# A change to a kernel

A Trainium2 kernel in raw Bass. Each change is traced through the code before it is run; then its result is given, and at the end why.

## The inputs

The reference program's inputs, by name, type and shape:

~~~text
x: float32 [8, 256, 512]
ctx_2048: float32 [8, 256, 512]
L0_xattn_Wq: float32 [512, 512]
L0_xattn_Wk: float32 [128, 512]
L0_xattn_Wv: float32 [128, 512]
L0_xattn_Wfc: float32 [512, 512]
L0_xattn_bfc: float32 [512]
L0_ffn_gate_weight: float32 [8, 512]
L0_ffn_gate_w: float32 [8, 352, 512]
L0_ffn_up_w: float32 [8, 352, 512]
L0_ffn_down_w: float32 [8, 512, 352]
L0_ffn_sh_gate_w: float32 [704, 512]
L0_ffn_sh_up_w: float32 [704, 512]
L0_ffn_sh_down_w: float32 [512, 704]
~~~

## The kernel

This version passes the check below. Parts that the changes do not touch are left out, as marked.

~~~python
from contextlib import ExitStack
import concourse.bass as bass
from concourse import mybir
F32 = mybir.dt.float32
BF16 = mybir.dt.bfloat16
I32 = mybir.dt.int32
F16 = mybir.dt.float16
ALU = mybir.AluOpType
ACT = mybir.ActivationFunctionType
AX = mybir.AxisListType
P = 128
D = 512
# ... lines 13 to 28 left out
NF = len(FT)
FP = NF * P
# ... lines 31 to 57 left out
PA, PB, PC = SH * EARLY, SLOTS, SH * (TILES - EARLY)
def build(nc, x, ctxT, wqT, wkvT, wfcT, bfc, gwT, wgu, wdn, out):
    def dram(name, shape, dt=F32):
        return nc.dram_tensor(name, shape, dt, kind="Internal").ap()
    q_parts = dram("q_parts", (2, KD, BLOCKS, P, BT), F16)
    k_parts = dram("k_parts", (2, BLOCKS, P, BT), F16)
# ... lines 64 to 68 left out
    xnT_dram = dram("xnT_dram", (TILES, P, 2 * D), F16)
# ... lines 70 to 74 left out
    with ExitStack() as ctx:
# ... lines 76 to 87 left out
        weights16 = weights[:].bitcast(F16)
# ... lines 89 to 99 left out
        at = 0
        q_st = [words(at + s * q_words, q_words).bitcast(F16).rearrange("p (g h t) -> p g h t", g=MG, h=HH) for s in range(4)]
# ... lines 102 to 108 left out
        at = DN0 + (NE - HELD) * DN_W
        KV_0 = at
        k_st = [words(at + s * k_words, k_words).bitcast(F16).rearrange("p (g t) -> p g t", g=MG) for s in range(4)]
# ... lines 112 to 115 left out
        xnT = [words(at + s * KD * BT, KD * BT).bitcast(F16).rearrange("p (s k t) -> p s k t", s=2, k=KD) for s in range(2)]
# ... lines 117 to 120 left out
        at = P1_0
# ... lines 122 to 126 left out
        wq16 = wq_words.bitcast(F16).rearrange("p (s k n) -> p s k n", s=2, k=KD)
        at += KD * D
        parts = [words(at + s * BT, BT).bitcast(F16).rearrange("p (s t) -> p s t", s=2) for s in range(3)]
# ... lines 130 to 137 left out
        at = P3_0
# ... lines 139 to 147 left out
        rows = sb("rows", [P, 8 * D])
# ... lines 149 to 203 left out
        nm = [rows[0:NM, 4 * D + s * P:4 * D + (s + 1) * P].bitcast(F16)
# ... lines 205 to 209 left out
        ln16 = [zero_row[:].bitcast(F16), ln16_sb[:].bitcast(F16)]
# ... lines 211 to 213 left out
        first_xT = [a.bitcast(F16) for a in a_in[0:2]]
        xT = [x.bitcast(F16) for x in xT]
        late_xT = [x.bitcast(F16) for x in tok_in]
# ... lines 217 to 220 left out
        h_sb = [sb(f"h{i}", [P, FP]) for i in range(2)]
        h16 = [h[:].bitcast(F16).rearrange("p (s f) -> p s f", s=2) for h in h_sb]
        silu_out = [h[:].rearrange("p (s f) -> p s f", s=2)[:, :, 0:F // 2] for h in h_sb]
        def two_parts(bank_):
            return bank_[:, 0:F].rearrange("p (s f) -> p s f", s=2)
        hT = [sb(f"hT{i}", [P, 2, NF, P], F16) for i in range(2)]
        route = sb("route", [P, 3, TILES, NE])
        logits, score, pos = route[:, 0], route[:, 1], route[:, 2]
        ident16 = tri[:].bitcast(F16)[:, 0:P]
# ... lines 230 to 246 left out
        lane_iota, tok_id = spare[:, 0:P // 2].bitcast(F16), spare[:, P // 2:P // 2 + TILES]
# ... lines 248 to 252 left out
        lane_hot = rows[:, 4 * D:8 * D].bitcast(F16).rearrange("p (n l) -> p n l", l=P)
        block_tok = [a.bitcast(F16)[:, 0:TILES * SLOTS].rearrange("p (t m) -> p t m", m=SLOTS)
# ... lines 255 to 262 left out
        y_factor, h_high, h_cut = sem("y_factor"), sem("h_high"), sem("h_cut")
        hT_ld = [sem(f"hT_ld{s}") for s in range(2)]
# ... lines 265 to 314 left out
        dn_done, y_evac = sem("dn_done"), sem("y_evac")
# ... lines 316 to 323 left out
        B0, C0 = PA, PA + PB
        GU_BANKS = [(0, 1), (2, 3)]
        Y_BANKS = [4, 5]
        last_hT = [bank[6 + a].bitcast(F16)[:, 0:FP].rearrange("p (j t) -> p j t", j=NF) for a in range(2)]
        XT_BANK, FIRST_ROWS = 7, 4
        TOTAL = PA + PB + PC
# ... lines 330 to 333 left out
        def shared_inv(c):
            return w_inv[:, NE + c:NE + c + 1]
        block = ctx.enter_context(nc.Block())
        @block.sync
        def _(sp):
# ... lines 339 to 498 left out
            def h_rows(w):
                s = w % 2
                sp.wait_ge(h_cut, w + 1)
                if w >= 2:
                    sp.wait_ge(dn_done, w - 1)
                sp.dma_start(hT[s][:].rearrange("p a j t -> p (a j) t"), h_sb[s][:].bitcast(F16),
                             transpose=True).then_inc(hT_ld[s], 16)
            store_lnT(TILES - 2, 0)
            h_rows(0)
# ... lines 508 to 513 left out
                sp.dma_start(xT[s], tile_of(xnT_dram, t)).then_inc(sx_ld[s], 16)
            def load_res_x2(t, s):
                sp.dma_start(tok_in[s], tile_of(x2_dram, t)).then_inc(x2_ld[s], 16)
            def store_base(t, s):
                sp.wait_ge(y_evac, 2 * t + 2)
                sp.dma_start(tile_of(x2_dram, t), tok_in[s]).then_inc(base_st[s], 16)
            for t in range(2):
                load_shared(t + 2, t)
            for w in range(B0):
                t, c = w // 2, w % 2
                if c == 1 and 2 <= t < EARLY - 2:
                    sp.wait_ge(u_ready, w + 1)
                    load_shared(t + 2, t % 2)
                if w >= 4 and c == 0:
                    store_base(t - 2, t % 2)
                if w > 0:
                    h_rows(w)
                if w == 1:
                    for s in range(2):
                        load_res_x2(s, s)
                    sp.wait_ge(dn_cut, SH)
                if w == 2:
                    sp.wait_ge(gu_cut, CUTS - HELD)
                    sp.wait_ge(gu_cut_v, HELD)
                    sp.wait_ge(fc_ready, TILES)
                    sp.wait_ge(xb_done, TILES)
                if w == 6:
                    sp.wait_ge(u_ready, 4)
                if 1 <= w < 8:
                    load_down(w - 1)
                if w == 2 * (EARLY - 3) + 1:
                    sp.wait_ge(table_ready, 1)
                    load_down(NE - 1)
                if w >= 5 and c == 1 and t < EARLY:
                    sp.wait_ge(base_st[t % 2], 16 * ((t - 2) // 2 + 1))
                    load_res_x2(t, t % 2)
            def load_late(m, s):
                sp.dma_start(late_xT[s], tile_of(xnT_dram, m + EARLY)).then_inc(lx_ld[s], 16)
            def store_slots(n, s):
                sp.wait_ge(y_evac, B0 + 1 + n)
                sp.dma_start(tile_of(slot_y_tiles, n), mid[s]).then_inc(y_st[s], 16)
            def load_res(t, q):
                sp.dma_start(res_out[q], tile_of(x2_dram, t)).then_inc(cx2_ld[q % 4], 16)
            def store_out(t, done, q):
                sp.wait_ge(out_done, done + 1)
                sp.dma_start(tile_of(out_tiles, t), gather_2[q]).then_inc(out_st[q % 4], 16)
            def slot_rows(m, s):
                sp.wait_ge(xt_ready, m + 1)
                sp.wait_ge(u_ready, B0 + m - 1)
                sp.dma_start(xT[s].rearrange("p (k t) -> p k t", t=P), x16[s], transpose=True).then_inc(sx_ld[s], 16)
            for w in range(B0, C0):
                if w == B0:
                    store_base(EARLY - 2, 0)
                h_rows(w)
                if w == B0 + 1:
                    store_base(EARLY - 1, 1)
                if w >= B0 + 2:
                    store_slots(w - B0 - 2, w % 2)
                m = w - B0 + 3
                if FIRST_ROWS <= m < SLOTS:
                    slot_rows(m, m % 2)
                if m == SLOTS + 1:
                    for s in range(2):
                        sp.wait_ge(sx_ld[s], SX_SEEN + 16 * len(range(FIRST_ROWS + s, SLOTS, 2)))
                        load_late(s, s)
            def store_pair(m, side):
                store_out(m + side * EARLY, late_done(m) if side else early_done(m), 2 * m + side)
            def load_pair(m, side):
                if m < EARLY:
                    load_res(m + side * EARLY, 2 * m + side)
            for w in range(C0, TOTAL):
                m, c = (w - C0) // 2, (w - C0) % 2
                if c == 0 and m >= 2:
                    store_pair(m - 2, 1)
                    if m < EARLY - 1:
                        load_pair(m, 1)
                if c == 1 and m + 2 < EARLY:
                    sp.wait_ge(u_ready, w + 1)
                    load_late(m + 2, m % 2)
                if c == 1 and 1 <= m < EARLY - 1:
# ... lines 594 to 601 stand in the diff
                    store_pair(2, 0)
                    load_pair(4, 0)
                if m == 0:
                    store_slots(w - B0 - 2, w % 2)
                    if c == 1:
                        for first in range(2):
                            for side in range(2):
                                load_pair(first, side)
            store_pair(EARLY - 1, 0)
            store_pair(EARLY - 2, 1)
            sp.wait_ge(y_evac, TOTAL)
            sp.dma_start(tile_of(out_tiles, TILES - 1), gather_2[TILES - 1]).then_inc(out_st[3], 16)
            for q in range(4):
                sp.wait_ge(out_st[q], OUT_SEEN[q] + 16 * EARLY // 2)
        @block.gpsimd
        def _(pool):
            def select(out_, pattern, op, base_, mult_):
                nc.gpsimd.affine_select(out=out_, in_=out_, compare_op=op, fill=0.0, base=base_,
                                        pattern=pattern, channel_multiplier=mult_).then_inc(pstep, 1)
            for s in range(2):
                nc.gpsimd.memset(h_sb[s][:], 0.0)
            nc.gpsimd.memset(zero_row[:], 0.0).then_inc(consts, 1)
            nc.gpsimd.memset(ident[:], 1.0)
            nc.gpsimd.memset(tri[:], 1.0)
            nc.gpsimd.memset(lower[:], 1.0)
            nc.gpsimd.memset(ones[:], 1.0).then_inc(pstep, 1)
            pool.wait_ge(pstep, 1)
            select(ident[:], [[-1, P]], ALU.is_equal, 0, 1)
            select(tri[:], [[1, P]], ALU.is_gt, 0, -1)
            select(lower[:], [[1, NE // 2], [-1, NE // 2]], ALU.is_gt, 0, 0)
            nc.gpsimd.iota(iota_f[:], [[1, SLOTS + 1]], base=0, channel_multiplier=0,
                           allow_small_or_imprecise_dtypes=True).then_inc(pstep, 1)
            pool.wait_ge(pstep, 5)
            nc.gpsimd.engine_nop().then_inc(consts, 1)
            for n in range(BLOCKS):
                nc.gpsimd.memset(v_res[n], 0.0).then_inc(v_ones, 1)
                pool.wait_ge(v_ones, 2 * n + 1)
                nc.gpsimd.memset(v_res[n][:, :, :, HD:HD + 1], 1.0).then_inc(v_ones, 1)
            pool.wait_ge(v_ones, 2 * BLOCKS)
            pool.wait_ge(ln_done, 2 * TPB)
            for s in range(4):
                for side in range(SIDES):
                    nc.gpsimd.memset(k_st[s][SIDE * side + SIDE // 2:SIDE * (side + 1)], ONE).then_inc(kones, 1)
            pool.wait_ge(kones, 4 * SIDES)
            for n in range(2, BLOCKS):
                pool.wait_ge(ln_scales, n - 1)
                for a in range(TPB):
                    nc.gpsimd.tensor_scalar(x_in[n % 3][:, a, :], x_in[n % 3][:, a, :], mvs[n % 2][:, a, 0:1],
                                            rstds[n % 2][:, a:a + 1], ALU.subtract, ALU.mult).then_inc(ln_pool, 1)
            cut_order = list(range(2 * HELD, CUTS)) + list(range(2 * HELD))
            def load_cut(c):
                h = cut_order[c]
                nc.gpsimd.dma_start(stage_p2[c % 2], wgu[h // 2, :, h % 2 * HALF:(h % 2 + 1) * HALF]).then_inc(gu_ld[c % 2], 16)
            def load_held(h):
                nc.gpsimd.dma_start(stage_p3[h % 3], wgu[h // 2, :, h % 2 * HALF:(h % 2 + 1) * HALF]).then_inc(gu_ld[h % 3], 16)
            def scaled_weights(c):
                return stage_p2[c % 2] if c < CUTS_P2 else stage_p3[(c - CUTS_P2) % 3], w_scale[:, cut_order[c] // 2:cut_order[c] // 2 + 1]
            def scale_weights(c):
                stage, scale = scaled_weights(c)
                pool.wait_ge(gu_first, c + 1)
                nc.gpsimd.tensor_tensor(stage, stage, scale.broadcast_to([P, HALF]), ALU.mult).then_inc(gu_scaled, 1)
            def pool_cuts(c):
                return c + 1 if c < CUTS_P2 else CUTS_P2 + (c - CUTS_P2) // 2 + 1
            def second_part(c):
                stage, _ = scaled_weights(c)
                high, low = cut_place(cut_order[c])
                pool.wait_ge(gu_scaled, pool_cuts(c))
                nc.gpsimd.tensor_tensor(low, stage, high, ALU.subtract).then_inc(gu_cut, 1)
                pool.wait_ge(gu_cut, pool_cuts(c))
            def cut_weights(c):
                stage, scale = scaled_weights(c)
                high, _ = cut_place(cut_order[c])
                pool.wait_ge(gu_ld[c % 2], 16 * (c // 2 + 1))
                nc.gpsimd.tensor_tensor(high, stage, scale.broadcast_to([P, HALF]), ALU.mult).then_inc(gu_first, 1)
                scale_weights(c)
                second_part(c)
                if c + 2 < CUTS_P2:
                    load_cut(c + 2)
            pool.wait_ge(kq_ready, KQ * BLOCKS)
            pool.wait_ge(scale_done, 1)
# ... lines 682 to 747 left out
            for q in range(2 * EARLY):
# ... lines 749 to 751 left out
                elif q > 0:
                    pool.wait_ge(u_ready, C0 + 2 + q)
# ... lines 754 to 758 left out
        def _(act):
# ... lines 760 to 882 left out
                nc.scalar.activation(cut_place(h)[0], stage_p3[h % 3], ACT.Copy,
                                     scale=w_scale[:, h // 2:h // 2 + 1]).then_inc(gu_first, 1)
            for t in range(2, TILES):
                lnt_out(t - 2, t % 2, t // 2 - 1)
                if t + 1 < TILES:
                    ot_evac(t + 1, (t + 1) % 2)
                std2(t)
                if t >= 3:
                    gate_out(t - 3, (t - 3) % 2)
                if t - 2 < 2 * HELD:
                    first_part(t - 2)
                if t == 2:
                    act.wait_ge(scale_done, 2)
                if 2 * HELD + 2 <= t < 2 * HELD + 2 + SH:
                    e = NE + t - 2 * HELD - 2
                    dn_first(e, [dn_raw(e % 3)])
            def silu(w, par, n, inv):
                act.wait_ge(g_ready, w + 1)
                if not (isinstance(w, int) and w < 2):
                    act.wait_ge(hT_ld[par], n * 16)
                nc.scalar.activation(silu_out[par], two_parts(bank[GU_BANKS[par][0]]), ACT.Silu, scale=inv).then_inc(sil_done, 1)
            def square(w, par):
                act.wait_ge(h_raw, w + 1)
                nc.scalar.activation(bank[GU_BANKS[par][0]][:, 0:F], bank[GU_BANKS[par][1]][:, 0:F], ACT.Square,
                                     accum_out=h_sum[:, par:par + 1]).then_inc(h_square, 1)
            def hidden_high(w, par):
                act.wait_ge(h_factor, w + 1)
                nc.scalar.activation(h16[par][:, 0, 0:F], bank[GU_BANKS[par][1]][:, 0:F], ACT.Copy,
                                     scale=h_scale[:, par:par + 1]).then_inc(h_high, 1)
            def cut_down(e):
                if e == 0:
                    act.wait_ge(dn_ld, 16 * (NE - 3))
                else:
                    act.wait_ge(dn_cut, SH + e)
                if e == 5:
                    act.wait_ge(dn_ld_late, 32)
                if e == NE - 1:
                    act.wait_ge(dn_ld_last, FC_SEEN + 48)
                dn_first(e, [dn_raw(e + 1)] if e < NE - 1 else [zero_row[:], ln16_sb[:], dn_tail[:]])
            def unit(w, par, n, inv, between=None):
                silu(w, par, n, inv)
                if between is not None:
                    between()
                square(w, par)
                hidden_high(w, par)
            gate_out(TILES - 3, 1)
            lnt_out(TILES - 2, 0, TILES // 2 - 1)
            silu(0, 0, 0, shared_inv(0))
            gate_out(TILES - 2, 0)
            square(0, 0)
            hidden_high(0, 0)
            lnt_out(TILES - 1, 1, TILES // 2 - 1)
            silu(1, 1, 0, shared_inv(1))
            gate_out(TILES - 1, 1)
            square(1, 1)
            hidden_high(1, 1)
            act.wait_ge(soft_in, 1 + SOFT_SEEN)
            nc.scalar.activation(score, score, ACT.Exp).then_inc(soft_exp, 1)
            assert TOTAL % 2 == 1 and B0 % 2 == 0 and C0 % 2 == 1
            for w in range(2, B0):
                unit(w, w % 2, w // 2, shared_inv(w % 2), None if w < CUT_W else lambda: cut_down(w - CUT_W))
            def routed_unit(j, par, n):
                unit(j + B0, par, n, inv_now[:, par, 0:1])
            def x_high(m, s, n, seen):
                act.wait_ge(slot_ld[s], n * 16 + 16)
                if seen is not None:
                    act.wait_ge(sx_ld[s], seen)
                nc.scalar.activation(x16[s][:, 0:D], slot_in[s], ACT.Copy, scale=X_SCALE).then_inc(x_cut_high, 1)
            routed_unit(0, 0, B0 // 2)
            for j in range(1, 3):
                routed_unit(j, j % 2, (B0 + j) // 2)
                m = j + 3
                act.wait_ge(base_st[m % 2], 16 * EARLY // 2)
                x_high(m, m % 2, m // 2, None)
            with act.Fori(0, (SLOTS - 7) // 2) as i:
                for r in range(2):
                    routed_unit(i * 2 + (3 + r), 1 - r, i + (B0 // 2 + 1 + r))
                    x_high(i * 2 + (6 + r), r, i + 3, i * 16 + (SX_SEEN + 16))
            m = SLOTS - 1
            routed_unit(m - 3, 1, (B0 + m - 3) // 2)
# ... lines 963 to 971 stand in the diff
        @block.tensor
        def _(pe):
            def project_k(n):
                if n > 0:
                    pe.wait_ge(rest_done, n * KQ + 1)
                    pe.wait_ge(c_ld[n % 2], 16 * ((n + 1) // 2))
                for k in range(KD):
                    if n == 0:
                        pe.wait_ge(c_first[k], 32)
                    mm = nc.tensor.matmul(bank[0], wkv_sb[:, k, 0:P], cxT[n % 2][:, k, :], start=(k == 0), stop=(k == KD - 1))
                mm.then_inc(kq_ready, 1)
            def project_v(n, a):
                for k in range(KD):
                    mm = nc.tensor.matmul(bank[5][:, a * P:(a + 1) * P], cxT[n % 2][:, k, a * P:(a + 1) * P],
                                          wkv_sb[:, k, P:2 * P], start=(k == 0), stop=(k == KD - 1))
                if a == TPB - 1:
                    mm.then_inc(v_ready, 1)
            def project_q(n, m, between=None):
                if n > 0:
                    pe.wait_ge(rest_done, n * KQ + Q_BANKS[n][m] + 1)
                else:
                    pe.wait_ge(wq_low, m + 1)
                if n == BLOCKS - 1 and m == KD - 1:
                    pe.wait_ge(rest_done, (n + 1) * KQ + 2)
                if n == BLOCKS - 1 and Q_BANKS[n][m] == 3:
                    pe.wait_ge(nm_done, 1)
                if Q_BANKS[n][m] == 4:
                    pe.wait_ge(kq_read, n + 2)
                for k in range(KD):
                    for i, (xp, wp) in enumerate(((0, 0), (0, 1), (1, 0))):
                        mm = nc.tensor.matmul(bank[Q_BANKS[n][m]], wq16[:, wp, k, m * P:(m + 1) * P], xnT[n % 2][:, xp, k, :],
                                              start=(k == 0 and i == 0), stop=(k == KD - 1 and i == 2))
                    if k == KD - 1:
                        mm.then_inc(kq_ready, 1)
                    if between is not None and k % 2 == 1:
                        between(k // 2)
            def top_transpose(c, at):
                nc.tensor.transpose(at[0:1, 0:P], kq_max[:, c:c + 1], ident[:]).then_inc(kq_t, 1)
            def top_back(i, at):
                pe.wait_ge(kq_row_done, i + 1)
                nc.tensor.transpose(at[:, P:P + 1], kq_row[i % 2], ident[0:1, 0:1]).then_inc(kq_tt, 1)
            def max_fill(v, s, j, qt, banks=(0, 2)):
                two = banks[0] != banks[1]
                if not (isinstance(v, int) and v == 0 and j == 0 and qt == 0):
                    pe.wait_ge(max_done, v * (2 * UG) + (2 * j + qt - (1 if two else 0)))
                g, b = j // UB, j % UB
                for side in reversed(range(SIDES)):
                    for h in range(HH):
                        lo, hi = SIDE * side, SIDE * side + STACK
                        mm = nc.tensor.matmul(bank[banks[qt] + side][:, h * SEQ:(h + 1) * SEQ],
                                              q_st[s][lo:hi, g, h, b * SEQ + qt * P:b * SEQ + (qt + 1) * P],
                                              k_st[s][lo:hi, g, b * SEQ:(b + 1) * SEQ], start=True, stop=True,
                                              tile_position=(lo, 0))
                mm.then_inc(max_ready, 1)
            def unit_ready(v, s, n):
                pe.wait_ge(st_ld[s], (n + 1) * (16 * 2 * SIDES * len(PARTS_Q)))
            def max_transpose(v, par, to):
                pe.wait_ge(max_done, v * (2 * UG) + 2 * UG)
                nc.tensor.transpose(bank[to][0:NM, MXT:MXT + P], mx[par], ident[:]).then_inc(mxt_ready, 1)
            def x_transpose(n, a):
                if n < 2:
                    pe.wait_ge(ln_done, n * TPB + a + 1)
                else:
                    pe.wait_ge(ln_pool, (n - 2) * TPB + a + 1)
                if n > 0 and a >= 2:
                    pe.wait_ge(rest_done, n * KQ + a)
                for k in range(KD):
                    tr = nc.tensor.transpose(bank[XT_BANKS[a]][:, k * P:(k + 1) * P],
                                             x_in[n % 3][:, a, k * P:(k + 1) * P], ident[:])
                tr.then_inc(xT_ready, 1)
            for n in range(BLOCKS):
                last = n == BLOCKS - 1
                project_k(n)
                if n == 0:
                    for a in range(TPB):
                        x_transpose(0, a)
                    project_v(0, 0)
                    pe.wait_ge(consts, 2)
                    pe.wait_ge(wq_square, 1)
                    top_transpose(WQ, bank[3])
# ... lines 1052 to 1216 left out
            with pe.Fori(1, BLOCKS - 1) as i:
# ... lines 1218 to 1228 left out
            def gate_up(w, par, x_T, gu):
                if not (isinstance(w, int) and w < 2):
                    pe.wait_ge(h_cut, w - 1)
# ... lines 1232 to 1238 left out
            def down(w, par, n, dn):
                pe.wait_ge(hT_ld[par], n * 16 + 16)
                if not (isinstance(w, int) and w < 2):
                    pe.wait_ge(y_evac, w - 1)
                for j in range(NF):
                    for n, (hp, wp) in enumerate(((0, 0), (0, 1), (1, 0))):
                        mm = nc.tensor.matmul(bank[Y_BANKS[par]][:], hT[par][:, hp, j, :], dn(wp, j),
                                              start=(j == 0 and n == 0), stop=(j == NF - 1 and n == 2))
                mm.then_inc(dn_done, 1)
# ... lines 1248 to 1338 left out
            with pe.Fori(0, (SLOTS - 5) // 2) as i:
# ... lines 1340 to 1345 left out
            def late_up(m, s, n, c):
                if c == 0:
                    pe.wait_ge(lx_ld[s], n * 16 + (16 + LX_SEEN[s]))
                gate_up(m * 2 + (C0 + c), (C0 + c) % 2, late_xT[s], shared_gu(c))
            def late_down(m, c):
                down(m * 2 + (C0 + c), (C0 + c) % 2, m + (C0 + c) // 2, shared_dn(c))
# ... lines 1352 to 1359 left out
            with pe.Fori(1, (TILES - EARLY) // 2) as i:
# ... lines 1361 to 1367 left out
            pe.wait_ge(h_cut, TOTAL)
# ... lines 1369 to 1372 left out
            pe.wait_ge(h_high, TOTAL + 1)
            pe.wait_ge(h_cut, TOTAL + 1)
            pe.wait_ge(y_evac, TOTAL - 2)
            for j in range(NF):
                for n, (hp, wp) in enumerate(((0, 0), (0, 1), (1, 0))):
                    mm = nc.tensor.matmul(bank[Y_BANKS[0]][:], hT[0][:, hp, j, :], shared_dn(1)(wp, j),
                                          start=(j == 0 and n == 0), stop=(j == NF - 1 and n == 2))
            mm.then_inc(dn_done, 1)
        @block.vector
        def _(dve):
# ... lines 1383 to 1649 left out
            def hidden_low(w, par):
                dve.wait_ge(h_high, w + 1)
                nc.vector.scalar_tensor_tensor(h16[par][:, 1, 0:F], bank[GU_BANKS[par][1]][:, 0:F], h_scale[:, par:par + 1],
                                               h16[par][:, 0, 0:F], ALU.mult, ALU.subtract).then_inc(h_cut, 1)
# ... lines 1654 to 1658 left out
            def add_down(w, par, col, to):
                dve.wait_ge(dn_done, w + 1)
# ... lines 1661 to 1808 left out
            def early_hidden(w):
                hidden(w, w % 2, shared_inv(w % 2))
# ... lines 1811 to 1889 left out
            def slot_result(m, s, n):
                dve.wait_ge(dn_done, m + (B0 + 1))
# ... lines 1892 to 1929 left out
            with dve.Fori(0, (SLOTS - 7) // 2) as i:
# ... lines 1931 to 1955 left out
            def late_sum(m, c):
# ... lines 1957 to 1959 left out
                else:
                    dve.wait_ge(y_evac, m * 2 + (C0 + 1))
                add_down(m * 2 + (C0 + c), (C0 + c) % 2, (C0 + c) % 2, res_out[q])
            def late_out(m):
                q, n, t = 2 * m + 1, m // 2, m + EARLY
                dve.wait_ge(y_evac, m * 2 + (C0 + 2))
# ... lines 1966 to 1971 left out
            def late_unit(m, c):
                hidden(m * 2 + (C0 + c), (C0 + c) % 2, shared_inv(c))
                hidden_factor(m * 2 + (C0 + c), (C0 + c) % 2)
            def late_low(m, c):
                hidden_low(m * 2 + (C0 + c), (C0 + c) % 2)
            def late_factor(m, c):
                par = (C0 + c) % 2
                down_factor(m * 2 + (C0 + c), par, shared_dn_inv(c), par, m * 2 + (C0 + c - 1))
# ... lines 1980 to 1998 left out
            for m in range(2, EARLY):
# ... lines 2000 to 2006 left out
                if m == last:
                    early_out(last, 0)
                    hidden(m * 2 + (C0 + 1), (C0 + 1) % 2, shared_inv(1))
                    early_out(last, 1)
                    hidden_factor(m * 2 + (C0 + 1), (C0 + 1) % 2)
# ... lines 2012 to 2019 left out
            nc.vector.tensor_copy(hT[0][:, 1, :, :], last_hT[1]).then_inc(h_cut, 1)
# ... lines 2021 to 2028 left out
            for c in range(2):
                if c == 1:
                    dve.wait_ge(y_evac, TOTAL - 1)
                add_down(TOTAL - 2 + c, (C0 + c) % 2, (C0 + c) % 2, gather_2[q])
# ... lines 2033 to 2070 left out
~~~

## The check

Each version is built for the chip and then run in the instruction-level simulator with its race detector on. The run must end, and the outputs must be finite and agree with the reference within bounds. A version can fail by a data race, a semaphore race, a deadlock, NaN or inf, wrong values, a read of memory that it has not written, or a refusal by the build. The simulator fills memory that was never written with NaN and refuses most reads of bytes that still belong to an earlier tile.

## Change 1, to the kernel above

~~~diff
--- before.py
+++ after.py
@@ -594,8 +594,6 @@
                     side_m = m - 1 if m < 3 else m
                     store_pair(side_m, 0)
                     load_pair(side_m + 2, 0)
-                if w < TOTAL - 1:
-                    h_rows(w)
                 if c == 0 and m == EARLY - 1:
                     load_pair(m, 1)
                 if c == 0 and m == 3:
@@ -963,9 +961,15 @@
             x_high(m, 0, m // 2, SX_SEEN + 16 * ((m - FIRST_ROWS) // 2))
             for j in range(SLOTS - 3, SLOTS):
                 routed_unit(j, j % 2, (B0 + j) // 2)
-            with act.Fori(C0 // 2, (TOTAL - 1) // 2) as i:
-                for par in range(2):
-                    unit(i * 2 + (par + 1), 1 - par, i + par, shared_inv(par))
+            def late_rows(w, s):
+                act.wait_ge(h_cut, w + 1)
+                act.wait_ge(dn_done, w - 1)
+                act.dma_start(hT[s][:].rearrange("p a j t -> p (a j) t"), h_sb[s][:].bitcast(F16),
+                              transpose=True).then_inc(hT_ld[s], 16)
+            for w in range(C0, TOTAL):
+                unit(w, w % 2, w // 2, shared_inv((w - C0) % 2))
+                if w < TOTAL - 1:
+                    late_rows(w, w % 2)
             act.wait_ge(dn_done, TOTAL - 2)
             act.wait_ge(xt_ready, SLOTS + 1)
             nc.scalar.copy(hT[0][:, 0, :, :], last_hT[0]).then_inc(h_high, 1)
~~~

### Trace

1. Hunk 1: SP loses `if w < TOTAL - 1: h_rows(w)` for w = C0..TOTAL-2. This touches waits on h_cut and dn_done, the read of h_sb[s], the write of hT[s], and +16 on hT_ld[s]. Hunk 2: ACT's `Fori` of `unit` becomes a Python loop. `late_rows(w, w % 2)` follows each unit except the last, and sends the same transposing DMA from ACT.

2. Do the units keep their indices? C0 and TOTAL are odd by `assert TOTAL % 2 == 1 and B0 % 2 == 0 and C0 % 2 == 1`. The old first trip i = C0//2 gave (w, par, n, inv) = (C0, 1, C0//2, shared 0), then (C0+1, 0, C0//2+1, shared 1). The new call gives w%2 = 1, w//2 = C0//2, inverse 0, and then 0, (C0+1)//2, 1. The old last trip i = (TOTAL-3)/2 gave TOTAL-2 and TOTAL-1; the new range ends there too. The arguments are identical.

3. Is each h_sb fully written before the ACT DMA reads it? The high half comes from `hidden_high` (h_high w+1). DVE's `hidden_low` waits h_high w+1, writes the low half and increments h_cut. `act.wait_ge(h_cut, w + 1)` therefore covers both halves. The ACT-written half needs no trust in ACT's program order.

4. Is hT[s] free? The previous reader is down(w-2), whose completion makes dn_done w-1. For C0 the wait is C0-1, which covers down(C0-2). A middle w = C0+4 waits C0+3, covering down(C0+2); the last, TOTAL-2, waits TOTAL-3, covering down(TOTAL-4). The dropped `if w >= 2` is always true here. This write is ordered.

5. Can h_sb be overwritten under the DMA? silu(C0+2), parity 1, waits hT_ld[1] >= 16*(C0//2+1). Odd transposes 1..C0 number C0//2+1, so C0's is included. For TOTAL-1, n = (TOTAL-1)/2 equals the even transposes 0..TOTAL-3. Both close with `act.wait_ge(hT_ld[par], n * 16)`.

6. Could SP and ACT increments of one semaphore mix? hT_ld[1] gets C0-2 from SP, then C0 from ACT. The latter waits down(C0-2), which had waited for the full count of its transpose. hT_ld[0] gets C0-1 from SP, then C0+1 from ACT after dn_done C0, so after down(C0-1). Two increments in flight never share a semaphore.

7. Are two transposing streams in flight together? The Trainium skill's DMA page says transposes from SP and ACT in flight together can silently corrupt both outputs, and that the later stream must wait for the earlier one's full count. `late_rows(C0)` waits down(C0-2) and h_cut C0+1, and silu(C0) waited hT_ld[1] only up to C0-2. SP's `h_rows(C0-1)` uses hT_ld[0], and no printed ACT wait before `late_rows(C0)` names its completion. DVE might supply it through work on unit C0-1 before `hidden_low(C0)`, but that order is left out. This is a real chip hazard at one handover. The two transfers touch disjoint memory (hT[0], hT[1], and different h_sb), so it is not a byte race as such. A whole unit of gate/up, silu, square and cut also comes before h_cut C0+1.

8. Does ACT's new blocking close a cycle? ACT waits h_cut w+1 before silu(w+1). DVE's hidden_low(w) needs h_high w+1, already issued by ACT. dn_done w-1 needs down(w-2), which needs hT_ld for w-2, issued two trips earlier, and y_evac w-3. gate_up(w+1) needs h_cut w. A cycle needs DVE to place hidden(w+1) before hidden_low(w); the split `late_unit`/`late_low` order is left out, so only this remains open. The printed edges form no cycle.

9. Which SP actions leaned on the removed waits? At w = C0+1, `load_pair` for q = 0..3 follows `store_slots`, which waits y_evac B0+1+(SLOTS-1) = C0. That puts the last routed result behind it, and stands beyond dn_done C0; the lost h_cut C0+2 could matter only to an alias left out. Later loads follow a store: q=4 follows store_pair(0,0), q=5 store_pair(0,1), and q=2(EARLY-1)+1 store_pair(EARLY-3,1), each behind out_done. `load_late(m + 2, m % 2)` keeps u_ready w+1.

10. Does the tail hold? ACT's copy to hT[0] waits dn_done TOTAL-2, covering down(TOTAL-3), the last reader of hT[0] before it. Unit TOTAL-1 gets no DMA, as before.

11. Is the operand legal? The skill allows a DMA transpose from ACT (HWDGE), 2-byte dtype, SBUF destination; F16 and hT satisfy these, and the shapes are those SP used.

12. Weighing: the unserialised handover of step 7 ranks first as a possible fault, the unseen DVE order of step 8 second. The riskiest new access, the write of hT[s] from ACT, closes with `act.wait_ge(dn_done, w - 1)`. The forecast is a pass in the simulator, with reserve for these two.

Verdict before the run: it passes the check (chance of passing: 68 in 100).

### Result

The version failed with a data race.

~~~text
RaceCondition: Serialization hazard (transpose DMA then transpose DMA): the earlier instruction completes at semaphore $118 >= 448 and engine Activation has only waited for $118 >= 432 when the current instruction issues; two descriptor streams (different issuing engines or SWDGE queues) may have crossbar transposes in flight at the same time. On trn2 both complete with status ok while whole source rows can land in the wrong columns of both destinations. Make that engine wait for the value the earlier instruction completes at, its full completion count: a smaller count, or waiting only until the earlier instruction has issued, is not enough.
Earlier instruction:
I-1017 :  SP DmaTransposeAnt wait:S[dn_done]>=53 out=[dt.float16@sb_hT0_set:[[768, 128], [128, 6], [1, 128]]] in=[dt.float16@sb_h0_set:[[768, 128], [1, 768]]] tile_src_rows=16 tile_src_cols=128  update:S[hT_ld0]+=16
Current instruction:
I-3031 : ACT DmaTransposeAnt wait:S[dn_done]>=54 out=[dt.float16@sb_hT1_set:[[768, 128], [128, 6], [1, 128]]] in=[dt.float16@sb_h1_set:[[768, 128], [1, 768]]] tile_src_rows=16 tile_src_cols=128  update:S[hT_ld1]+=16
~~~

## Trying a fix

Step 7 found it. The earlier instruction is `h_rows(C0 - 1)`, SP's transpose of `h0`, complete at hT_ld0 448; Activation's 432 is only its predecessor's count. `late_rows(C0)`, writing `hT1` after dn_done 54, needs the full (C0 + 1) // 2 = 28 increments of 16.

~~~diff
--- before.py
+++ after.py
@@ -965,4 +965,6 @@
                 act.wait_ge(h_cut, w + 1)
                 act.wait_ge(dn_done, w - 1)
+                if w == C0:
+                    act.wait_ge(hT_ld[1 - s], 16 * ((C0 + 1) // 2))
                 act.dma_start(hT[s][:].rearrange("p a j t -> p (a j) t"), h_sb[s][:].bitcast(F16),
                               transpose=True).then_inc(hT_ld[s], 16)
~~~

At w = C0 = 55 the new wait names hT_ld[0] >= 448, so ACT's first transpose follows SP's last. SP had already waited for the full `sx_ld` counts of `slot_rows`. The next increment of hT_ld[0] is ACT's own, after this wait. SP's needs, h_cut 55 and dn_done 53, are met before ACT blocks. The remaining risk is a second fault hidden by this one, in left-out lines or among the earlier SP transposes. Chance of passing: 85 in 100.

The patched version passed the check.

The pass confirms that waiting for the full count before ACT's first transpose clears the reported hazard and deadlocks nothing in the simulator; the patched version was not run on a chip. The patch cures the fault and keeps the whole change. It adds one wait, under `if w == C0`, and gives up only the overlap of SP's last hidden-row transpose with ACT's first. The printed lines show no other place to mend.

## Why change 1 failed

The DMA page of the Trainium skill decides the case: transposes issued from SP and from ACT are two streams, and the later stream's first transpose must wait for the earlier stream's full completion count.

Before the change, SP issued every one of these hT transposes, so they formed one stream and needed no such wait between them. The skill reports measured silent corruption on trn2 when transposes of two streams overlap. Whether this pair overlaps on a chip was not run.

The trace in hindsight. Step 7 found the exact pair and quoted the rule. It then played the finding down as "not a byte race as such" because the buffers are disjoint. Step 12 ranked it first among the possible faults and still forecast a simulator pass. The rule concerns streams and not addresses, and the race detector checks it.

It also offered "a whole unit of gate/up, silu, square and cut" as separation. That is elapsed work, which does not stand in for a wait on the transpose's completion. It never counted ACT's own wait on hT_ld[0]: `act.wait_ge(hT_ld[par], n * 16)` in silu(C0-1) stops one transpose short, which the printed code shows.

The possible DVE ordering was only a guess. Step 8's open deadlock question does not appear in the patched version, which keeps the same loop and ran to the end in the simulator.

To carry over. When transposing DMAs move from one issuing engine to another, check that every transpose of the old engine has reached its full completion count, by a wait of the new engine or through waits that lead to it, before the new engine issues its first. Disjoint buffers and elapsed work do not replace that wait.
